# A change to a kernel

A Trainium2 kernel in raw Bass. Each change is traced through the code before it is run; then its result is given, and at the end why.

## The inputs

From the reference program:

~~~python
kernel_name = 'mk_sandwich_d1_jaxref_r8_4e29d8'
~~~

The reference program's inputs, by name, type and shape:

~~~text
L0_attn_x: float32 [16, 512, 128]
L0_attn_ln_w: float32 [4, 128]
L0_attn_ln_b: float32 [4, 128]
L0_attn_log_dt: float32 [4, 128]
L0_attn_A_re_log: float32 [4, 128, 32]
L0_attn_A_im: float32 [4, 128, 32]
L0_attn_C_re: float32 [4, 128, 32]
L0_attn_C_im: float32 [4, 128, 32]
L0_attn_D_skip: float32 [4, 128]
L0_attn_W_out: float32 [4, 256, 128]
L0_attn_b_out: float32 [4, 256]
L0_ffn_w1: float32 [8, 512, 128]
L0_ffn_w2: float32 [8, 128, 256]
L0_ffn_router_w: float32 [8, 128]
~~~

## The kernel

This version passes the check below. Parts that the changes do not touch are left out, as marked.

~~~python
import concourse.bass as bass
from concourse import mybir
from contextlib import ExitStack
P = 128
NL, H, N = 4, 128, 32
B, L = 16, 512
J = L // P
TILES = J * B
CHUNK = 16
CHUNKS = TILES // CHUNK
PART = 8
NORMS = TILES // PART
QUADS = TILES // 4
# ... lines 14 to 17 left out
UNITS = [range(q, q + 2) for q in range(0, QUADS - 2, 2)] + [range(QUADS - 2, QUADS - 1), range(QUADS - 1, QUADS)]
E, I = 8, 256
# ... lines 20 to 25 left out
XTS = [2 * P * tiles // XP + E for tiles in SEG_TILES]
FIRSTS = [sum(XTS[:g]) for g in range(SEGS)]
EXPERT_TILES = sum(XTS)
MOST_X = max(XTS)
UNROLL = 8
RING = 8
NA, NB = 16, 32
GROUP = 4
GROUPS = H // GROUP
SLOTS = 12
TOEP_SLOTS = SLOTS + 3
WORK_SLOTS = 8
SUM_GROUP, TURN_GROUP, BIAS_LAG = 5, 9, 11
KPAD = 128
KROW = KPAD + L
# ... lines 41 to 49 left out
TWO_PI = 6.283185307179586
TWO_PI_HI = 6.28125
TWO_PI_LO = TWO_PI - TWO_PI_HI
Z_SCALE = 1024.0
K_SCALE = 8192.0
W_SCALE = 256.0
# ... lines 56 to 61 stand in the diff
        self.eng, self.sem, self.base, self.n = eng, sem, base, 0
    def done(self, ins):
        ins.then_inc(self.sem, 1)
        self.n += 1
    def after(self):
        self.eng.wait_ge(self.sem, self.base + self.n)
def n_at(n):
    return n if isinstance(n, int) else EXPERT_TILES // 2
def tile_steps(eng, step):
    def straight(n, new_turn=False):
        step(n, n % RING, lambda o, d: (n + o) // d, new_turn)
    turns = (EXPERT_TILES - 1 - 6) // UNROLL
# ... lines 74 to 80 left out
def build(nc, x, a_re_log, a_im, c_re, c_im, log_dt, d_skip, ln_w, ln_b, w_out, b_rows, w1, w2, router, out):
    kd = nc.dram_tensor("kernels_dram", [NL, H, KROW, 2], F16)
# ... lines 83 to 85 left out
    with ctx:
        def sb(name, shape):
            return ctx.enter_context(nc.sbuf_tensor(name, shape, F32))
        def sem(name):
            return ctx.enter_context(nc.semaphore(name))
        psum = ctx.enter_context(nc.psum_tensor("bank", [P, 8, 512], F32))
        bank = [psum[:, i, :] for i in range(8)]
        hres = sb("hres", [P, TILES, H])
# ... lines 94 to 100 left out
        toep_flat = toep[:, 0:WORK_SLOTS].rearrange("p s g l -> p (s g l)")
# ... lines 102 to 112 left out
        mean_of, rstd_of, shift_of = (sb(name, [P, CHUNKS, CHUNK]) for name in ("mean_of", "rstd_of", "shift_of"))
# ... lines 114 to 116 left out
        ident = sb("ident", [P, P])
        wo_cur = sb("wo_cur", [P, 2 * H])
        w_cur = sb("w_cur", [P, H])
# ... lines 120 to 130 left out
        half_pi = sb("half_pi", [P, 1])
        def shift_part(p):
            return shift_of[:, p // 2, p % 2 * PART:(p % 2 + 1) * PART]
        def mean_part(p):
            return mean_of[:, p // 2, p % 2 * PART:(p % 2 + 1) * PART]
        def rstd_part(p):
            return rstd_of[:, p // 2, p % 2 * PART:(p % 2 + 1) * PART]
        def var_part(p):
            return var[:, p % 2 * PART:(p % 2 + 1) * PART]
        def gate_of(q):
            return psum[:, q % 2 * 2:q % 2 * 2 + 2, :].rearrange("p b (t n) -> p (b t) n", t=2)[:, :, H:2 * H]
        def value_of(q):
            return psum[:, q % 2 * 2:q % 2 * 2 + 2, :].rearrange("p b (t n) -> p (b t) n", t=2)[:, :, 0:H]
        def tiles_of(buf, quads):
            return buf[:, :, :].rearrange("p c t -> p (c t)")[:, quads[0] * 4:(quads[-1] + 1) * 4]
        par = ln_tmp[:, 4:12, :]
# ... lines 147 to 153 stand in the diff
        q_im = big(zbuf, H * NB, NB)
        ybuf_flat = toep[:, WORK_SLOTS:SLOTS].rearrange("p s g l -> p (s g l)")
# ... lines 156 to 169 stand in the diff
                     for half in (ln_tmp, sm) for at in range(0, CHUNK, 4)]
        unit_bufs = [ln_tmp[:, at:at + 4, :] for at in range(0, CHUNK, 4)]
        k_row = ln_tmp[:, 0:4, :].rearrange("p a h -> p (a h)")
        k_pair = k_row.bitcast(F16).rearrange("p (l k) -> p l k", k=2)
        k_sum = ln_tmp[:, 4:8, :].rearrange("p a h -> p (a h)")
        y_bias = ln_tmp[:, :, :].rearrange("p a h -> p (a h)").rearrange("p (j h t) -> p j h t", j=J, t=4)
        wo = sm[:, 12:14, :].rearrange("p a h -> p (a h)")
        b_rest = [sm[0:3, 2 * k:2 * k + 2, :].rearrange("p a h -> p (a h)") for k in range(3)]
        b_piece = sm[0:3, 6:9, :].rearrange("p a h -> p (a h)").bitcast(BF16).rearrange("p (k n) -> p k n", k=3)
        router_sb = sb("router_sb", [P, E])
# ... lines 180 to 210 left out
        n_tiles, ends, base = (part(E) for _ in range(3))
# ... lines 212 to 226 left out
        s_const, s_iota, s_sel = sem("const_ready"), sem("iota_ready"), sem("sel_ready")
        s_dve, s_lay_dve = sem("dve_steps"), sem("layer_dve_steps")
        s_act, s_wo = sem("act_steps"), sem("wo_ready")
        s_w_in, s_wo_in = sem("norm_weight_loaded"), sem("out_weights_loaded")
        s_k_row, s_k_sum, s_yb_ps, s_yb = (sem("k_row_loaded"), sem("k_sum_ready"),
                                                     sem("y_bias_psum"), sem("y_bias_ready"))
# ... lines 233 to 241 stand in the diff
        s_blk0 = sem("blk_zeroed")
        s_same0, s_same, s_bound_in, s_bound, s_pw, s_pwT, s_unscale = (
            sem("same_layer_zeroed"), sem("same_layer_ready"), sem("bound_terms"), sem("bound_psum"),
            sem("unscale_rows"), sem("unscale_psum"), sem("unscale_ready"))
# ... lines 246 to 252 stand in the diff
        s_yT, s_gelu, s_w, s_glu_in = sem("yT_done"), sem("gelu_done"), sem("w_done"), sem("glu_in")
        s_glu, s_hadd = sem("glu_done"), sem("h_added")
        s_x2, s_z2, s_z2T, s_z2sb = sem("x_reloaded"), sem("z2_ready"), sem("z2T_psum"), sem("z2T_ready")
        s_x1, s_bn2, s_z2_in, s_lead, s_lexp, s_weight = (sem("x1_ready"), sem("z2_stats_done"), sem("z2_norm_in"),
                                                         sem("logits_less_top"), sem("logits_exp"), sem("token_weights"))
# ... lines 258 to 261 left out
        s_scat = [sem(f"scattered{c}") for c in range(CHUNKS)]
        s_gath = [sem(f"gathered{p}") for p in range(NORMS)]
# ... lines 264 to 270 left out
        s_h_in, s_h = sem("first_norm_in"), sem("h_ready")
        s_res, s_out = sem("result_ready"), sem("out_stored")
        glu16 = glu_work.rearrange("p a b n -> p (a b n)").bitcast(F16).rearrange("p (s g l k) -> p s g l k", s=2, g=GROUP, k=2)
        def toep_slot(g):
            s = g % TOEP_SLOTS
            if s < SLOTS:
                return toep16[:, s]
            return glu16[:, s - SLOTS] if s < SLOTS + 2 else toep_last[:, :, :].bitcast(F16).rearrange("p g (l k) -> p g l k", k=2)
        block = ctx.enter_context(nc.Block())
        @block.sync
        def _(sp):
            sp.dma_start(par[:, 0, :], a_re_log).then_inc(s_par, 16)
            for layer in range(NL):
                sp.dma_start(par[layer * N:(layer + 1) * N, 1, :],
                             bass.AP(log_dt.tensor, layer * H, [[0, N], [1, H]])).then_inc(s_par, 16)
# ... lines 286 to 288 left out
            for k, row_of in ((7, d_skip),):
                for layer in range(NL):
                    sp.dma_start(par[layer * N:(layer + 1) * N, k, :],
                                 bass.AP(row_of.tensor, layer * H, [[0, N], [1, H]])).then_inc(s_scale, 16)
            sp.dma_start(hres[:, :, :], x).then_inc(s_x, 16)
            sp.dma_start(lnb[:, :], ln_b).then_inc(s_wts, 16)
            sp.dma_start(w_cur[:, :], bass.AP(ln_w.tensor, 0, [[0, P], [1, H]])).then_inc(s_w_in, 16)
            sp.dma_start(router_sb[:, :], router).then_inc(s_wts, 16)
            sp.wait_ge(s_const, 1)
            sp.dma_start(kd[:, :, 0:KPAD, :].rearrange("l h k i -> h l (k i)"),
                         zeros.bitcast(F16)).then_inc(s_kz, 16)
            for g in range(SEGS):
# ... lines 301 to 333 stand in the diff
            sp.wait_ge(s_bu, NL)
            sp.wait_ge(s_wo, 2 * NL)
            sp.dma_start(stage[0], w1[:, 0:E // 2, :]).then_inc(s_ew[0], 16)
            last_in_ybuf = max(g for g in range(GROUPS) if WORK_SLOTS <= g % TOEP_SLOTS < SLOTS)
            sp.wait_ge(s_conv, GROUPS + (NL - 1) * GROUPS + last_in_ybuf + 1)
            sp.dma_start(ybuf[:, :, :], x).then_inc(s_x2, 16)
            sp.wait_ge(s_conv, GROUPS + NL * GROUPS)
# ... lines 341 to 359 left out
            for g in range(SEGS):
                first, xt = FIRSTS[g], XTS[g]
# ... lines 362 to 380 left out
            for p in range(NORMS):
                tiles = slice(p * PART, (p + 1) * PART)
                sp.wait_ge(s_res, p + 1)
                sp.dma_start(out[:, tiles, :], hres[:, tiles, :]).then_inc(s_out, 16)
            sp.wait_ge(s_out, 16 * NORMS)
        @block.gpsimd
        def _(pool):
# ... lines 388 to 399 stand in the diff
                rows = slice(layer * N, (layer + 1) * N)
                nc.gpsimd.memset(same_layer[rows, rows], 1.0).then_inc(s_same, 1)
            pool.wait_ge(s_same, NL)
            pool.wait_ge(s_sel, 3)
            nc.gpsimd.affine_select(out=ident[:, :], in_=ident[:, :], compare_op=ALU.not_equal, fill=1.0,
# ... lines 405 to 428 stand in the diff
            def moments_of(steps, quads, stats, sums, diff, m2, s_in):
                n = len(quads) * 4
                first = quads[0] % 4 * 4
                at = slice(first, first + n)
                mean_u, rstd_u, shift_u = (tiles_of(buf, quads) for buf in (mean_of, rstd_of, shift_of))
                steps.done(G.tensor_tensor(sums[:, at, :], stats[:, at, 1:3], stats[:, at, 4:6], ALU.add))
                steps.done(G.tensor_tensor(diff[:, at], stats[:, at, 1], stats[:, at, 4], ALU.subtract))
                steps.after()
                steps.done(G.tensor_tensor(diff[:, at], diff[:, at], diff[:, at], ALU.mult))
                steps.done(G.tensor_scalar(m2[:, at], sums[:, at, 1], 4.0 / H, 4.0 * EPS, ALU.mult, ALU.add))
# ... lines 439 to 445 left out
            def weigh(layer):
                pool.wait_ge(s_w_in, (layer + 1) * 16)
                for g in range(GROUPS - 2):
                    pool.wait_ge(s_y, 4 + layer * GROUPS + g + 1)
# ... lines 450 to 460 left out
            pool.wait_ge(s_conv, GROUPS + NL * GROUPS)
            nc.gpsimd.iota(rank, pattern=[[-1, E]], base=E, channel_multiplier=0,
                           allow_small_or_imprecise_dtypes=True).then_inc(s_mc, 1)
            nc.gpsimd.iota(tile_no, pattern=[[1, MOST_X]], base=0, channel_multiplier=0,
                           allow_small_or_imprecise_dtypes=True).then_inc(s_mc, 1)
# ... lines 466 to 468 left out
            nc.gpsimd.affine_select(out=below, in_=all_ones, compare_op=ALU.is_gt, fill=0.0,
                                    base=0, pattern=[[1, P]], channel_multiplier=-1).then_inc(s_mc, 1)
# ... lines 471 to 493 left out
            def gather(p, k, at=0, n=PART, last_tile=None):
# ... lines 495 to 498 left out
                for t in range(p * PART + at, p * PART + at + n):
                    if last_tile is not None:
                        after_a_tile(last_tile)
                    nc.gpsimd.indirect_dma_start(
                        out=y_of(k, t)[:, 0, :], out_offset=None, in_=y_sorted[g][:, :],
                        in_offset=bass.IndirectOffsetOnAxis(ap=slot[:, k, t:t + 1], axis=0)).then_inc(s_gath[p], 16)
# ... lines 505 to 524 left out
            for p in range(NORMS - 2, NORMS):
                for k in range(2):
                    for at_t in range(0, PART, 4):
                        gather(p, k, at_t, 4)
                        if r < NORMS - 2:
                            last_root(r)
                            r += 1
            for r in range(NORMS - 2, NORMS):
                last_root(r)
        @block.scalar
        def _(act):
            A = nc.scalar.activation
            act.wait_ge(s_par, 16 * (4 + NL))
            A(sm[:, 0, :], par[:, 1, :], ACT.Exp).then_inc(s_exp1, 1)
# ... lines 539 to 581 stand in the diff
            act.wait_ge(s_unscale, 1)
            def normalize(q, base, unit, by_dve):
                act.wait_ge(s_norm_in, unit)
                if q >= len(norm_bufs):
                    act.wait_ge(s_z, base * QUADS + q - len(norm_bufs) + 1)
                rstd_q, shift_q = tiles_of(rstd_of, [q]), tiles_of(shift_of, [q])
                for k in range(4 - by_dve):
                    A(norm_bufs[q % len(norm_bufs)][:, :, k], hres[:, q * 4 + k, :], ACT.Identity,
                      scale=rstd_q[:, k:k + 1], bias=shift_q[:, k:k + 1]).then_inc(s_norm, 1)
            def high_part(q, base, norms, norms_dve, scale=2.0 * Z_SCALE):
                act.wait_ge(s_norm, norms)
                act.wait_ge(s_norm_dve, norms_dve)
                A(z_conv[:, q, :, :, 0], norm_bufs[q % len(norm_bufs)], ACT.Copy, scale=scale).then_inc(s_z1, 1)
# ... lines 595 to 600 left out
            def in_conv(layer):
                A(b_cur[:, :], lnb[:, bass.ds(layer, 1)], ACT.Copy, scale=Z_SCALE).then_inc(s_cur, 1)
                A(unscale_cur[:, :], unscale[:, bass.ds(layer, 1)], ACT.Copy).then_inc(s_cur, 1)
                act.wait_ge(s_yb_ps, layer + 1)
                A(y_bias.rearrange("p j h t -> p (j h) t"), bank[4].unsqueeze(2).to_broadcast([P, J * H, 4]), ACT.Copy).then_inc(s_yb, 1)
                act.wait_ge(s_wo_in, (layer + 1) * 16)
                for half, scale in ((0, 0.5), (1, 1.0)):
                    cols = slice(half * H, (half + 1) * H)
                    A(wo_cur[:, cols], wo[:, cols], ACT.Copy, scale=scale).then_inc(s_wo, 1)
                act.wait_ge(s_cur, (layer + 1) * 2)
            def glu_parts(layer):
                def gelu(q):
# ... lines 613 to 615 left out
                    A(g_act[:, q % 2, :, :], back, ACT.Gelu_apprx_tanh, scale=unscale_cur[:, 0:1]).then_inc(s_gelu, 1)
                def tanh(q):
                    act.wait_ge(s_w, layer * QUADS + q + 1)
                    act.wait_ge(s_glu, layer * QUADS + q + 1)
                    A(g_tanh[:, q % 2], gate_of(q), ACT.Tanh, scale=0.5).then_inc(s_glu_in, 1)
                return gelu, tanh
            with act.Fori(0, NL - 1) as layer:
# ... lines 623 to 625 left out
                def normalize_q(q):
                    unit = [q in quads for quads in UNITS].index(True)
# ... lines 628 to 646 left out
            def high_weights(i):
                act.wait_ge(s_ew[i], 16)
                if i == 0:
                    act.wait_ge(s_conv, GROUPS + NL * GROUPS)
                A(pair_of[i][:, 0], stage[i], ACT.Copy, scale=W_SCALE).then_inc(s_whi, 1)
            def normalize_h(q):
                act.wait_ge(s_norm_in, CHUNKS + (NL - 1) * len(UNITS) + q // 2 + 1)
# ... lines 654 to 656 left out
                for k in range(4):
                    A(unit_bufs[q % len(unit_bufs)][:, k, :], hres[:, q * 4 + k, :], ACT.Identity,
                      scale=rstd_q[:, k:k + 1], bias=shift_q[:, k:k + 1]).then_inc(s_norm, 1)
            def normalize_z2(q):
                act.wait_ge(s_z2_in, q // 2 + 1)
                rstd_q, shift_q = tiles_of(rstd_of, [q]), tiles_of(shift_of, [q])
                for k in range(4):
                    A(ybuf[:, q * 4 + k, :], hres[:, q * 4 + k, :], ACT.Identity,
                      scale=rstd_q[:, k:k + 1], bias=shift_q[:, k:k + 1]).then_inc(s_z2, 1)
            def z2T_copy(q):
                act.wait_ge(s_z2T, q + 1)
                A(z2T[:, q % 2, :], bank[4], ACT.Copy).then_inc(s_z2sb, 1)
# ... lines 669 to 682 left out
            A(logits, logits, ACT.Exp, scale=2.0).then_inc(s_lexp, 1)
            A(top[:, 1, :], top[:, 1, :], ACT.Exp, scale=2.0).then_inc(s_lexp, 1)
            def xT_high(n, k):
# ... lines 686 to 688 left out
                A(xT[:, k % 2, 0:XP], bank[k % 2][:, 0:XP], ACT.Copy, scale=2.0 * Z_SCALE).then_inc(s_xThi, 1)
            def step(n, k, div):
                if n_at(n) < EXPERT_TILES - 1:
                    xT_high(n + 1, k + 1)
                if n_at(n) < EXPERT_TILES:
                    act.wait_ge(s_hid, n + 1)
                    A(gate_act[:, k % 2, :], bank[2 + k % 2 * 2][:, :], ACT.Silu,
                      scale=1.0 / (Z_SCALE * W_SCALE)).then_inc(s_silu, 1)
                if n_at(n) >= 2:
# ... lines 698 to 702 left out
                    A(y_tile[:, m, :], bank[6 + m % 2][:, 0:2 * H], ACT.Copy,
                      scale=1.0 / (I_SCALE * W_SCALE)).then_inc(s_yout, 1)
                if n_at(n) < EXPERT_TILES:
                    act.wait_ge(s_inner, n + 1)
                    A(inner16[:, k % 4, 0, :], inner[:, k % 2, :], ACT.Copy,
                      scale=I_SCALE / (Z_SCALE * W_SCALE)).then_inc(s_ihi, 1)
            xT_high(0, 0)
            tile_steps(act, lambda n, k, div, _: step(n, k, div))
            for p in range(NORMS + 2):
                if p < NORMS:
                    if p == 0:
                        act.wait_ge(s_weight, 2)
                    act.wait_ge(s_gath[p], 16 * 2 * PART)
                    for t in range(PART):
                        y1 = y_of(0, p * PART, PART)[:, t, :]
                        A(y1, y1, ACT.Copy, scale=weight[:, 0, p * PART + t:p * PART + t + 1]).then_inc(s_w1y, 1)
                if p > 1:
                    act.wait_ge(s_last_in, p - 1)
                    for t in range(PART):
                        y1 = y_of(0, (p - 2) * PART, PART)[:, t, :]
                        A(y1, y1, ACT.Identity, scale=rstd_part(p - 2)[:, t:t + 1],
                          bias=shift_part(p - 2)[:, t:t + 1]).then_inc(s_last, 1)
        @block.tensor
        def _(pe):
            MM = nc.tensor.matmul
            pe.wait_ge(s_same, NL)
            pe.wait_ge(s_bound_in, 1)
            MM(bank[2][:, 0:H], same_layer, sm[:, 0, :], start=True, stop=True).then_inc(s_bound, 1)
            pe.wait_ge(s_pw, 1)
            nc.tensor.transpose(bank[3][:, 0:P], sm[:, 0, :], ident[:, :]).then_inc(s_pwT, 1)
            pe.wait_ge(s_sel, 5)
            pe.sem_inc(s_kps, 2)
            pe.wait_ge(s_dpad, 1)
            pe.wait_ge(s_qready, 2)
            with pe.Fori(0, 4) as g2:
                for s in range(2):
                    pe.wait_ge(s_blk, (g2 * 2 + s + 1) * 2 * NL)
                    pe.wait_ge(s_ksb, g2 * 2 + s + 1)
                    MM(bank[s][0:NL * NA, :], d_sel[:, :, :].rearrange("p l a -> p (l a)"),
                       d_row[:, bass.ds((g2 * 2 + s) * 16, 16), :], start=True, stop=False)
                    for c in range(16):
                        for k, q in ((0, q_re), (1, q_im)):
                            last = MM(bank[s][0:NL * NA, c * NB:(c + 1) * NB],
                                      cp_blk[:, s, k, c, :, :].rearrange("p l a -> p (l a)"),
                                      q[:, bass.ds((g2 * 2 + s) * 16 + c, 1), :].rearrange("p a b -> p (a b)"),
                                      start=False, stop=(c == 15 and k == 1))
                    last.then_inc(s_kps, 1)
            pe.wait_ge(s_ones, 1)
            pe.sem_inc(s_conv, GROUPS)
            pe.wait_ge(s_wts, 16 * 2)
            def convolve(layer):
                pe.wait_ge(s_z, (layer + 1) * QUADS)
                for g in range(GROUPS):
                    users = len(range(g % TOEP_SLOTS, GROUPS, TOEP_SLOTS))
                    pe.wait_ge(s_toep[g % TOEP_SLOTS], (layer * users + g // TOEP_SLOTS + 1) * 16)
                    pe.wait_ge(s_y, layer * GROUPS + g + 1)
# ... lines 759 to 765 left out
                    last.then_inc(s_conv, 1)
# ... lines 767 to 771 left out
                pe.wait_ge(s_yfull, (layer + 1) * GROUPS)
# ... lines 773 to 861 left out
            def step(n, k, div, new_turn):
# ... lines 863 to 878 left out
                if n_at(n) >= 2:
# ... lines 880 to 886 left out
                    for t in range(2):
                        for piece in range(I // P):
                            for i, (px, pw) in enumerate(PARTS):
                                at_tok = piece * XP + t * P
                                last = MM(bank[6 + m % 2][:, t * H:(t + 1) * H], inner16[:, m % 4, px, at_tok:at_tok + P],
                                          w2_row[:, bass.ds(e + (pw * 2 + piece) * H, H)],
# ... lines 893 to 896 left out
        @block.vector
        def _(dve):
            V = nc.vector
            TT, STT, TS = V.tensor_tensor, V.scalar_tensor_tensor, V.tensor_scalar
# ... lines 901 to 918 stand in the diff
                if tiles is not None:
                    for k in range(CHUNK):
                        sp.done(V.bn_stats(stats[:, k, :], tiles(k)))
                sp.after()
                sp.done(TT(mean, stats[:, at, 1], stats[:, at, 4], ALU.add))
                sp.done(TT(diff[:, at], stats[:, at, 1], stats[:, at, 4], ALU.subtract))
                sp.done(TT(m2[:, at], stats[:, at, 2], stats[:, at, 5], ALU.add))
                sp.after()
                sp.done(TS(mean, mean, 0.5, None, ALU.mult))
                sp.done(STT(diff[:, at], diff[:, at], 0.25 / scale ** 2, diff[:, at], ALU.mult, ALU.mult))
                sp.done(TS(m2[:, at], m2[:, at], 1.0 / H / scale ** 2, EPS / scale ** 2, ALU.mult, ALU.add))
                sp.after()
                if roots is not None:
                    dve.wait_ge(s_rstd, roots)
                TT(var[:, at], m2[:, at], diff[:, at], ALU.add).then_inc(s_var, 1)
            def first_moments(i):
                which, c = FIRST_NORMS[i]
                if which == "h":
                    dve.wait_ge(s_h, (c + 1) * CHUNK)
                moments(st, lambda k: hres[:, c * CHUNK + k, :], mean_of[:, c], i if i > 0 else None,
                        scale=Z_SCALE if which == "h" else 1.0)
            def first_shift(c):
                dve.wait_ge(s_rstd, c + 1)
                STT(shift_of[:, c], mean_of[:, c], -1.0, rstd_of[:, c], ALU.mult, ALU.mult).then_inc(s_h_in, 1)
            st.done(V.memset(d_row, 0.0))
            dve.wait_ge(s_exp1, 2)
# ... lines 945 to 961 stand in the diff
            dve.wait_ge(s_e2, 3)
            st.done(TS(sm[:, 10, :], t, -1.0, 1.0, ALU.mult, ALU.add))
            st.after()
            st.done(V.reciprocal(sm[:, 10, :], sm[:, 10, :]))
            st.after()
            st.done(STT(sm[:, 11, :], t, 2.0, sm[:, 10, :], ALU.mult, ALU.mult))
            st.done(STT(sm[:, 14, :], sin_h, -2.0, sin_h, ALU.mult, ALU.mult))
# ... lines 969 to 1007 left out
            TT(sm[:, 0, :], sm[:, 14, :], sm[:, 15, :], ALU.add).then_inc(s_bound_in, 1)
# ... lines 1009 to 1011 left out
            st.done(TS(sm[:, 10, :], sm[:, 10, :], 1e-30, None, ALU.max))
# ... lines 1013 to 1015 left out
            TS(sm[:, 0, :], sm[:, 10, :], 1.0 / (K_SCALE * Z_SCALE), None, ALU.mult).then_inc(s_pw, 1)
            st.done(V.reciprocal(sm[:, 14, :], sm[:, 10, :]))
            st.after()
            st.done(STT(sm[:, 11, :], sm[:, 14, :], K_SCALE, sm[:, 11, :], ALU.mult, ALU.mult))
            st.done(STT(sm[:, 13, :], sm[:, 14, :], K_SCALE, sm[:, 13, :], ALU.mult, ALU.mult))
# ... lines 1021 to 1039 stand in the diff
                rstd_q, shift_q = tiles_of(rstd_of, [q]), tiles_of(shift_of, [q])
                for k in range(4 - by_dve, 4):
                    TS(norm_bufs[q % len(norm_bufs)][:, :, k], hres[:, q * 4 + k, :], rstd_q[:, k:k + 1],
                       shift_q[:, k:k + 1], ALU.mult, ALU.add).then_inc(s_norm_dve, 1)
            def low_part(q, i, scale=2.0 * Z_SCALE):
                dve.wait_ge(s_z1, i + 1)
                hi, lo = (z_conv[:, q, :, :, k] for k in range(2))
# ... lines 1047 to 1082 stand in the diff
                if q > 1:
                    low_part(q - 2, q - 2, 1.0)
            LAYER_STEPS = 12
            dve.sem_inc(s_y, 4)
            def in_conv(layer):
                sp = Steps(dve, s_lay_dve, layer * LAYER_STEPS)
                def reduce(g):
                    dve.wait_ge(s_conv, GROUPS + layer * GROUPS + g + 1)
                    V.tensor_reduce(y_conv[:, :, g].rearrange("p q c t -> p c q t"),
                                    bank[g % 4][:, :].rearrange("p (c q t k) -> p c q t k", c=GROUP, t=4, k=2),
                                    AX.X, ALU.add).then_inc(s_y, 1)
                def bias(g):
                    if g >= GROUPS - 2:
                        dve.wait_ge(s_w_in, (layer + 1) * 16)
                        dve.wait_ge(s_y, 4 + layer * GROUPS + g + 1)
# ... lines 1098 to 1101 left out
                    else:
                        dve.wait_ge(s_yw, layer * (GROUPS - 2) + g + 1)
# ... lines 1104 to 1106 left out
                    TT(y, y, b, ALU.add).then_inc(s_yfull, 1)
                def kernel_sum():
                    dve.wait_ge(s_k_row, (layer + 1) * 16)
# ... lines 1110 to 1114 left out
                    TS(k_sum, k_sum, b_cur[:, 0:1], None, ALU.mult).then_inc(s_k_sum, 1)
                def bias_rows():
                    dve.wait_ge(s_brow, (layer + 1) * 16)
# ... lines 1118 to 1129 left out
                    STT(bu_cur[:, :], b_piece[:, 2], ident[0:3, 2:3], b_rest[2], ALU.mult, ALU.add).then_inc(s_bu, 1)
# ... lines 1131 to 1148 left out
            def glu_parts(layer):
                def glu(q):
                    dve.wait_ge(s_glu_in, layer * QUADS + q + 1)
                    STT(g_out[:, q % 2], g_tanh[:, q % 2], 1.0, value_of(q), ALU.add, ALU.mult).then_inc(s_glu, 1)
                def residual(q):
                    dve.wait_ge(s_glu, 2 + layer * QUADS + q + 1)
                    h4 = hres[:, q * 4:(q + 1) * 4, :]
                    TT(h4, g_out[:, q % 2], h4, ALU.add).then_inc(s_hadd, 1)
                    dve.wait_ge(s_hadd, layer * QUADS + q + 1)
                    if q >= 4:
                        dve.wait_ge(s_norm_in, CHUNKS + layer * len(UNITS) + unit_of(q - 4) + 1)
                    for k in range(4):
                        V.bn_stats(stats[:, q % 4 * 4 + k, :], hres[:, q * 4 + k, :]).then_inc(s_bn, 1)
                return glu, residual
            with dve.Fori(0, NL - 1) as layer:
                in_conv(layer)
                glu, residual = glu_parts(layer)
                def normalize_q(q):
                    dve.wait_ge(s_norm_in, CHUNKS + layer * len(UNITS) + unit_of(q) + 1)
# ... lines 1168 to 1190 left out
            def add_x(q):
# ... lines 1192 to 1195 left out
                STT(hres[:, tiles, :], unit_bufs[q % len(unit_bufs)], 2.0, ybuf[:, tiles, :], ALU.mult, ALU.add).then_inc(s_x1, 1)
# ... lines 1197 to 1199 left out
                for k in range(4):
                    V.bn_stats(z2_stats[:, q % 4 * 4 + k, :], hres[:, q * 4 + k, :]).then_inc(s_bn2, 1)
            def low_weights(i):
                dve.wait_ge(s_whi, i + 1)
                STT(pair_of[i][:, 1], stage[i], W_SCALE, pair_of[i][:, 0], ALU.mult, ALU.subtract).then_inc(s_wlo, 1)
            def choose(c):
# ... lines 1206 to 1211 left out
                V.tensor_copy(logits[:, tiles, :], bank[5][:, 0:CHUNK * E].rearrange("p (t e) -> p t e", e=E)).then_inc(s_lread, 1)
# ... lines 1213 to 1232 left out
                TT(mask[:, 0:CHUNK], hot_of[:, 0, 0:CHUNK], hot_of[:, 1, 0:CHUNK], ALU.add).then_inc(s_mask, 1)
            def leads():
                TT(logits, logits, top[:, 0, :].unsqueeze(2).to_broadcast([P, TILES, E]), ALU.subtract).then_inc(s_lead, 1)
                TT(top[:, 1, :], top[:, 1, :], top[:, 0, :], ALU.subtract).then_inc(s_lead, 1)
            def token_weights():
# ... lines 1238 to 1240 left out
                V.reciprocal(weight[:, 0, :], total).then_inc(s_weight, 1)
# ... lines 1242 to 1357 left out
~~~

## The check

Each version is built for the chip and then run in the instruction-level simulator with its race detector on. The run must end, and the outputs must be finite and agree with the reference within bounds. A version can fail by a data race, a semaphore race, a deadlock, NaN or inf, wrong values, a read of memory that it has not written, or a refusal by the build. The simulator fills memory that was never written with NaN and refuses most reads of bytes that still belong to an earlier tile.

## Change 1, to the kernel above

~~~diff
--- before.py
+++ after.py
@@ -56,6 +56,7 @@
 I_SCALE = 16.0
 ROUND = 12582912.0
 PI = 3.1415925
+TURN = 6.283185
 FIRST_NORMS = [(which, c) for which in "xh" for c in range(TILES // CHUNK)]
 class Steps:
     def __init__(self, eng, sem, base=0):
@@ -147,7 +148,7 @@
         sm = sb("sm", [P, 16, H])
         d_row = glu_work[:].rearrange("p a b n -> p (a b n)").rearrange("p (h b) -> p h b", h=H)
         d_sel = sb("d_sel", [P, NL, NA])
-        iota = sb("iota", [P, NB + NA])
+        iota = sb("iota", [P, NB])
         def big(buf, at, n):
             return buf[:, at:at + H * n].rearrange("p (h n) -> p h n", h=H)
         q_re = big(zbuf, 0, NB)
@@ -156,14 +157,12 @@
         cp_re = big(ybuf_flat, 0, NA)
         cp_im = big(ybuf_flat, H * NA, NA)
         q_ang = big(ybuf_flat, 2 * H * NA, NB)
-        q_cnt = big(toep_flat, 6 * H * NA, NB)
+        q_mag = big(toep_flat, 6 * H * NA, NB)
         p_ang = big(toep_flat, 0, NA)
         p_cnt = big(toep_flat, H * NA, NA)
         p_mag = big(toep_flat, 2 * H * NA, NA)
         p_sin = big(toep_flat, 3 * H * NA, NA)
-        p_t1 = big(toep_flat, 4 * H * NA, NA)
-        p_t2 = big(toep_flat, 5 * H * NA, NA)
-        cp_blk = toep_flat[:, 6 * H * NA:8 * H * NA].rearrange("p (s k c l a) -> p s k c l a", s=2, k=2, c=16, l=NL)
+        cp_blk = toep_flat[:, 4 * H * NA:6 * H * NA].rearrange("p (s k c l a) -> p s k c l a", s=2, k=2, c=16, l=NL)
         k_sb = q_ang[0:NL * NA].bitcast(F16).rearrange("p h (b k) -> p h b k", k=2)
         zeros = ln_tmp[:, 0:4, :]
         norm_bufs = [half[:, at:at + 4, :].rearrange("p t h -> p (t h)").rearrange("p (h t) -> p h t", t=4)
@@ -233,9 +232,9 @@
         s_brow, s_bu, s_cur = sem("b_row_loaded"), sem("bu_ready"), sem("layer_columns_ready")
         s_yw, s_yfull = sem("y_weighted"), sem("y_biased")
         s_bn, s_moment = sem("bn_stats_done"), sem("moment_steps")
-        s_exp1, s_small, s_pmag, s_pcyc = sem("exp_small"), sem("small_ready"), sem("p_mag_in"), sem("p_cycles")
+        s_exp1, s_small, s_pcyc = sem("exp_small"), sem("small_ready"), sem("p_cycles")
         s_e2 = sem("act_small_done")
-        s_qmag_in, s_pmag_done, s_qmag_done = sem("q_mag_in"), sem("p_mag_done"), sem("q_mag_done")
+        s_pmag_done, s_qmag_done = sem("p_mag_done"), sem("q_mag_done")
         s_qcyc, s_ptrig, s_qtrig = sem("q_cycles"), sem("p_trig"), sem("q_trig")
         s_cp, s_qready, s_dpad = sem("cp_ready"), sem("q_ready"), sem("dpad_ready")
         s_blk, s_kps, s_ksb = sem("blk_staged"), sem("kernel_psum"), sem("kernel_evacuated")
@@ -246,7 +245,7 @@
         s_norm_in, s_norm, s_norm_dve, s_z1 = (sem("norm_in"), sem("normalized"), sem("normalized_by_dve"), sem("z_high"))
         s_ones = sem("ones_ready")
         s_k1 = sem("kernel_high")
-        s_kd, s_kz = sem("kernels_stored"), sem("pad_stored")
+        s_kd0, s_kd, s_kz = sem("first_kernels_stored"), sem("kernels_stored"), sem("pad_stored")
         s_var, s_rstd = sem("ln_var"), sem("ln_rstd")
         s_toep = [sem(f"toep_loaded{s}") for s in range(TOEP_SLOTS)]
         s_z, s_conv, s_y = sem("z_ready"), sem("conv_done"), sem("y_ready")
@@ -301,33 +300,43 @@
                 sp.dma_start(z_sorted[g][:, :].rearrange("(p n k) h -> p n (k h)", p=P, k=4),
                              ln_tmp[:, 0:4, :].rearrange("p a h -> p (a h)").unsqueeze(1)
                              .to_broadcast([P, XTS[g] * XP // P // 4, 4 * H])).then_inc(s_fill, 16)
-            sp.wait_ge(s_ksb, 2 + H // 16)
-            for layer in range(NL):
-                sp.dma_start(kd[layer, :, KPAD:KROW, :].rearrange("h (a b) k -> a h (b k)", b=NB),
-                             k_sb[layer * NA:(layer + 1) * NA].rearrange("p h b k -> p h (b k)")).then_inc(s_kd, 16)
-            sp.wait_ge(s_kd, 16 * NL)
-            sp.wait_ge(s_kz, 16)
-            def load_kernels(layer):
-                for g in range(GROUPS):
-                    s = g % TOEP_SLOTS
-                    if g == TOEP_SLOTS:
-                        sp.wait_ge(s_z, (layer + 1) * QUADS)
-                        sp.dma_start(k_row, bass.AP(kd, layer * (H * KROW * 2) + KPAD * 2, [[KROW * 2, P], [1, 2 * L]])
-                                     .bitcast(F32)).then_inc(s_k_row, 16)
-                        sp.dma_start(wo, bass.AP(w_out.tensor, layer * (2 * H), [[NL * 2 * H, P], [1, 2 * H]])).then_inc(s_wo_in, 16)
-                        sp.dma_start(b_rest[0], bass.AP(b_rows.tensor, layer * (2 * H), [[0, 3], [1, 2 * H]])).then_inc(s_brow, 16)
-                    last_user = g - TOEP_SLOTS if g >= TOEP_SLOTS else max(range(s, GROUPS, TOEP_SLOTS)) - GROUPS
-                    if SLOTS <= g < SLOTS + 2 and not (isinstance(layer, int) and layer == 0):
-                        sp.wait_ge(s_hadd, layer * QUADS)
-                        if g == SLOTS:
-                            sp.dma_start(w_cur[:, :], bass.AP(ln_w.tensor, layer * H, [[0, P], [1, H]])).then_inc(s_w_in, 16)
-                    else:
-                        sp.wait_ge(s_conv, layer * GROUPS + (GROUPS + last_user + 1))
-                    first = KPAD - (P - 1)
-                    src = bass.AP(kd, layer * (H * KROW * 2) + (g * GROUP * KROW + first) * 2,
-                                  [[2, P], [KROW * 2, GROUP], [1, 2 * L]])
-                    sp.dma_start(toep_slot(g).rearrange("p g l k -> p g (l k)"), src).then_inc(s_toep[s], 16)
-            load_kernels(0)
+            def load_group(layer, g):
+                s = g % TOEP_SLOTS
+                if g == TOEP_SLOTS:
+                    sp.wait_ge(s_z, (layer + 1) * QUADS)
+                    sp.dma_start(k_row, bass.AP(kd, layer * (H * KROW * 2) + KPAD * 2, [[KROW * 2, P], [1, 2 * L]])
+                                 .bitcast(F32)).then_inc(s_k_row, 16)
+                    sp.dma_start(wo, bass.AP(w_out.tensor, layer * (2 * H), [[NL * 2 * H, P], [1, 2 * H]])).then_inc(s_wo_in, 16)
+                    sp.dma_start(b_rest[0], bass.AP(b_rows.tensor, layer * (2 * H), [[0, 3], [1, 2 * H]])).then_inc(s_brow, 16)
+                last_user = g - TOEP_SLOTS if g >= TOEP_SLOTS else max(range(s, GROUPS, TOEP_SLOTS)) - GROUPS
+                if SLOTS <= g < SLOTS + 2 and not (isinstance(layer, int) and layer == 0):
+                    sp.wait_ge(s_hadd, layer * QUADS)
+                    if g == SLOTS:
+                        sp.dma_start(w_cur[:, :], bass.AP(ln_w.tensor, layer * H, [[0, P], [1, H]])).then_inc(s_w_in, 16)
+                else:
+                    sp.wait_ge(s_conv, layer * GROUPS + (GROUPS + last_user + 1))
+                first = KPAD - (P - 1)
+                src = bass.AP(kd, layer * (H * KROW * 2) + (g * GROUP * KROW + first) * 2,
+                              [[2, P], [KROW * 2, GROUP], [1, 2 * L]])
+                sp.dma_start(toep_slot(g).rearrange("p g l k -> p g (l k)"), src).then_inc(s_toep[s], 16)
+            def load_kernels(layer, first=0):
+                for g in range(first, GROUPS):
+                    load_group(layer, g)
+            KERNEL_GROUPS = H // 16
+            EARLY = 4
+            for kg in range(KERNEL_GROUPS):
+                sp.wait_ge(s_ksb, 2 + kg + 1)
+                for layer in range(NL):
+                    sp.dma_start(kd[layer, kg * 16:(kg + 1) * 16, KPAD:KROW, :].rearrange("h (a b) k -> a h (b k)", b=NB),
+                                 k_sb[layer * NA:(layer + 1) * NA, kg * 16:(kg + 1) * 16].rearrange("p h b k -> p h (b k)")
+                                 ).then_inc(s_kd0 if kg == 0 else s_kd, 16)
+                if kg == 1:
+                    sp.wait_ge(s_kz, 16)
+                    sp.wait_ge(s_kd0, 16 * NL)
+                    for g in range(EARLY):
+                        load_group(0, g)
+            sp.wait_ge(s_kd, 16 * NL * (KERNEL_GROUPS - 1))
+            load_kernels(0, EARLY)
             with sp.Fori(1, NL - 1) as layer:
                 load_kernels(layer)
             load_kernels(NL - 1)
@@ -388,12 +397,11 @@
             nc.gpsimd.memset(ln_tmp[:, 0:4, :], 0.0).then_inc(s_const, 1)
             nc.gpsimd.iota(iota[:, 0:NB], pattern=[[1, NB]], base=0, channel_multiplier=0,
                            allow_small_or_imprecise_dtypes=True).then_inc(s_iota, 1)
-            nc.gpsimd.iota(iota[:, NB:NB + NA], pattern=[[NB, NA]], base=0, channel_multiplier=0,
-                           allow_small_or_imprecise_dtypes=True).then_inc(s_iota, 1)
             nc.gpsimd.memset(ident[:, :], 0.0).then_inc(s_sel, 1)
             nc.gpsimd.memset(d_sel[:, :, :], 0.0).then_inc(s_sel, 1)
             nc.gpsimd.memset(neg_half[:, :], -0.5).then_inc(s_sel, 1)
             nc.gpsimd.memset(half_pi[:, :], TWO_PI / 4).then_inc(s_iota, 1)
+            nc.gpsimd.memset(cp_blk, 0.0).then_inc(s_blk0, 1)
             nc.gpsimd.memset(same_layer, 0.0).then_inc(s_same0, 1)
             pool.wait_ge(s_same0, 1)
             for layer in range(NL):
@@ -405,24 +413,10 @@
                                     base=0, pattern=[[-1, P]], channel_multiplier=1).then_inc(s_sel, 1)
             nc.gpsimd.affine_select(out=d_sel[:, :, 0:1], in_=d_sel[:, :, 0:1], compare_op=ALU.not_equal, fill=1.0,
                                     base=0, pattern=[[-N, NL], [0, 1]], channel_multiplier=1).then_inc(s_sel, 1)
-            pool.wait_ge(s_small, 1)
-            pool.wait_ge(s_iota, 2)
-            nc.gpsimd.tensor_tensor(p_mag, sm[:, 1, :].unsqueeze(2).to_broadcast([P, H, NA]),
-                                    iota[:, NB:NB + NA].unsqueeze(1).to_broadcast([P, H, NA]), ALU.mult).then_inc(s_pmag, 1)
-            nc.gpsimd.tensor_tensor(q_re, sm[:, 1, :].unsqueeze(2).to_broadcast([P, H, NB]),
-                                    iota[:, 0:NB].unsqueeze(1).to_broadcast([P, H, NB]), ALU.mult).then_inc(s_qmag_in, 1)
             def root(i, rstd=rstd[:, :], var=var[:, :]):
                 pool.wait_ge(s_var, i + 1)
                 nc.gpsimd.tensor_tensor(rstd, var, neg_half[:, 0:var.shape[1]], ALU.pow).then_inc(s_rstd, 1)
-            for i in range(2):
-                root(i, rstd_of[:, FIRST_NORMS[i][1]])
-            pool.wait_ge(s_qmag_done, 1)
-            pool.wait_ge(s_qtrig, 2)
-            nc.gpsimd.tensor_tensor(q_re, q_re, q_cnt, ALU.mult).then_inc(s_qready, 1)
-            nc.gpsimd.tensor_tensor(q_im, q_im, q_cnt, ALU.mult).then_inc(s_qready, 1)
-            pool.wait_ge(s_qready, 2)
-            nc.gpsimd.memset(cp_blk, 0.0).then_inc(s_blk0, 1)
-            for i in range(2, 2 * CHUNKS):
+            for i in range(2 * CHUNKS):
                 root(i, rstd_of[:, FIRST_NORMS[i][1]])
             G = nc.gpsimd
             MOMENT_STEPS = 7 * len(UNITS)
@@ -539,43 +533,59 @@
             A(sm[:, 2, :], par[:, 0, :], ACT.Exp).then_inc(s_exp1, 1)
             act.wait_ge(s_small, 1)
             A(sm[:, 3, :], sm[:, 1, :], ACT.Tanh, scale=0.5).then_inc(s_exp1, 1)
-            act.wait_ge(s_pmag, 1)
-            A(p_mag, p_mag, ACT.Exp).then_inc(s_pmag_done, 1)
-            act.wait_ge(s_qmag_in, 1)
-            act.wait_ge(s_qcyc, 1)
-            A(q_cnt, q_re, ACT.Exp).then_inc(s_qmag_done, 1)
-            act.wait_ge(s_iota, 3)
-            act.wait_ge(s_pcyc, 2)
+            for a in range(NA):
+                A(p_mag[:, :, a], sm[:, 1, :], ACT.Exp, scale=float(NB * a)).then_inc(s_pmag_done, 1)
+            for b in range(NB):
+                A(q_mag[:, :, b], sm[:, 1, :], ACT.Exp, scale=float(b)).then_inc(s_qmag_done, 1)
+            act.wait_ge(s_iota, 2)
+            act.wait_ge(s_pcyc, 1)
             A(sm[:, 5, :], sm[:, 4, :], ACT.Sin).then_inc(s_e2, 1)
             A(sm[:, 6, :], sm[:, 4, :], ACT.Sin, scale=0.5).then_inc(s_e2, 1)
             A(sm[:, 7, :], sm[:, 4, :], ACT.Abs).then_inc(s_act, 1)
-            A(p_sin, p_ang, ACT.Sin).then_inc(s_ptrig, 1)
+            act.wait_ge(s_pcyc, 2)
+            A(p_sin, p_ang, ACT.Sin, scale=-TURN).then_inc(s_ptrig, 1)
+            act.wait_ge(s_act, 1)
+            A(sm[:, 8, :], sm[:, 7, :], ACT.Sin, bias=half_pi[:, 0:1], scale=-1.0).then_inc(s_e2, 1)
             act.wait_ge(s_ptrig, 1)
             A(p_ang, p_ang, ACT.Abs).then_inc(s_act, 1)
             act.wait_ge(s_act, 2)
-            A(sm[:, 8, :], sm[:, 7, :], ACT.Sin, bias=half_pi[:, 0:1], scale=-1.0).then_inc(s_e2, 1)
-            A(p_cnt, p_ang, ACT.Sin, bias=half_pi[:, 0:1], scale=-1.0).then_inc(s_ptrig, 1)
-            act.wait_ge(s_qcyc, 2)
-            A(q_im, q_ang, ACT.Sin, scale=-1.0).then_inc(s_qtrig, 1)
+            A(p_cnt, p_ang, ACT.Sin, bias=half_pi[:, 0:1], scale=-TURN).then_inc(s_ptrig, 1)
+            act.wait_ge(s_qcyc, 1)
+            A(q_im, q_ang, ACT.Sin, scale=TURN).then_inc(s_qtrig, 1)
             act.wait_ge(s_qtrig, 1)
             A(q_ang, q_ang, ACT.Abs).then_inc(s_act, 1)
             act.wait_ge(s_act, 3)
-            act.wait_ge(s_qmag_done, 1)
-            A(q_re, q_ang, ACT.Sin, bias=half_pi[:, 0:1], scale=-1.0).then_inc(s_qtrig, 1)
-            act.wait_ge(s_cp, 1)
-            act.wait_ge(s_blk0, 1)
-            for g in range(H // 16):
+            A(q_re, q_ang, ACT.Sin, bias=half_pi[:, 0:1], scale=-TURN).then_inc(s_qtrig, 1)
+            def block(g):
                 act.wait_ge(s_kps, g + 1)
                 for layer in range(NL):
                     rows = slice(layer * N, (layer + 1) * N)
                     for k, src in ((0, cp_re), (1, cp_im)):
                         A(cp_blk[rows, g % 2, k, :, layer, :], src[rows, g * 16:(g + 1) * 16, :],
                           ACT.Copy).then_inc(s_blk, 1)
-                act.wait_ge(s_h_in, g // 2 + 1)
+            def first_normal(p):
+                act.wait_ge(s_h_in, p // 2 + 1)
                 for k in range(PART):
-                    tile = hres[:, g * PART + k, :]
-                    A(tile, tile, ACT.Identity, scale=rstd_part(g)[:, k:k + 1],
-                      bias=shift_part(g)[:, k:k + 1]).then_inc(s_h, 1)
+                    tile = hres[:, p * PART + k, :]
+                    A(tile, tile, ACT.Identity, scale=rstd_part(p)[:, k:k + 1],
+                      bias=shift_part(p)[:, k:k + 1]).then_inc(s_h, 1)
+            first_normal(0)
+            first_normal(1)
+            act.wait_ge(s_cp, 1)
+            act.wait_ge(s_blk0, 1)
+            for g in range(3):
+                block(g)
+            first_normal(2)
+            block(3)
+            block(4)
+            first_normal(3)
+            block(5)
+            block(6)
+            first_normal(4)
+            block(7)
+            for p in range(5, NORMS):
+                first_normal(p)
+            act.wait_ge(s_kps, 2 + H // 16)
             act.wait_ge(s_wts, 16 * 2)
             act.wait_ge(s_pwT, 1)
             A(unscale[:, :], bank[3][:, 0:P:N], ACT.Copy).then_inc(s_unscale, 1)
@@ -901,18 +911,21 @@
             dve.sem_inc(s_ksb, 2)
             dve.sem_inc(s_glu, 2)
             st = Steps(dve, s_dve)
-            def turns(ang, cnt, after_count=None):
+            def turn_off(out, ang, cnt):
                 st.done(TS(cnt, ang, 1.0 / TWO_PI, ROUND, ALU.mult, ALU.add))
                 st.after()
                 st.done(TS(cnt, cnt, ROUND, None, ALU.subtract))
                 st.after()
-                st.done(STT(ang, cnt, -TWO_PI_HI, ang, ALU.mult, ALU.add))
-                st.after()
-                st.done(STT(ang, cnt, -TWO_PI_LO, ang, ALU.mult, ALU.add))
-                st.after()
-                if after_count is not None:
-                    dve.sem_inc(after_count, 1)
-                return TS(ang, ang, PI, -PI, ALU.min, ALU.max)
+                st.done(STT(out, cnt, -TWO_PI_HI, ang, ALU.mult, ALU.add))
+                st.after()
+                st.done(STT(out, cnt, -TWO_PI_LO, out, ALU.mult, ALU.add))
+                st.after()
+            def part_of_turn(ang, cnt, unit, n):
+                st.done(TT(ang, over(unit, n), iota[:, 0:n].unsqueeze(1).to_broadcast([P, H, n]), ALU.mult))
+                st.after()
+                st.done(TS(cnt, ang, ROUND, None, ALU.add))
+                st.after()
+                return STT(ang, cnt, ROUND, ang, ALU.subtract, ALU.subtract)
             def over(v, n):
                 return v.unsqueeze(2).to_broadcast([P, H, n])
             def moments(sp, tiles, mean=mean[:, :], roots=None, at=slice(0, CHUNK), scale=1.0):
@@ -945,17 +958,19 @@
             STT(sm[:, 1, :], sm[:, 2, :], -1.0, sm[:, 0, :], ALU.mult, ALU.mult).then_inc(s_small, 1)
             st.done(TT(sm[:, 9, :], par[:, 2, :], sm[:, 0, :], ALU.mult))
             st.after()
-            st.done(V.tensor_copy(sm[:, 4, :], sm[:, 9, :]))
-            dve.wait_ge(s_iota, 3)
-            st.done(TT(p_ang, over(sm[:, 9, :], NA), iota[:, NB:NB + NA].unsqueeze(1).to_broadcast([P, H, NA]), ALU.mult))
-            st.done(TT(q_ang, over(sm[:, 9, :], NB), iota[:, 0:NB].unsqueeze(1).to_broadcast([P, H, NB]), ALU.mult))
-            st.after()
-            turns(sm[:, 4, :], sm[:, 10, :]).then_inc(s_pcyc, 1)
-            turns(p_ang, p_cnt).then_inc(s_pcyc, 1)
-            turns(q_ang, q_cnt, s_qcyc).then_inc(s_qcyc, 1)
+            turn_off(sm[:, 11, :], sm[:, 9, :], sm[:, 10, :])
+            TS(sm[:, 4, :], sm[:, 11, :], PI, -PI, ALU.min, ALU.max).then_inc(s_pcyc, 1)
+            st.done(TS(sm[:, 14, :], sm[:, 11, :], 1.0 / TWO_PI, None, ALU.mult))
+            st.done(TS(sm[:, 12, :], sm[:, 11, :], float(NB), None, ALU.mult))
+            st.after()
+            turn_off(sm[:, 13, :], sm[:, 12, :], sm[:, 10, :])
+            st.done(TS(sm[:, 15, :], sm[:, 13, :], 1.0 / TWO_PI, None, ALU.mult))
+            st.after()
+            dve.wait_ge(s_iota, 2)
+            part_of_turn(p_ang, cp_re, sm[:, 15, :], NA).then_inc(s_pcyc, 1)
+            part_of_turn(q_ang, q_re, sm[:, 14, :], NB).then_inc(s_qcyc, 1)
             dve.wait_ge(s_x, 16)
             first_moments(0)
-            first_moments(1)
             t, sin_y, sin_h, cos_y, e_re, e_im = (sm[:, k, :] for k in (3, 5, 6, 8, 12, 13))
             aim = par[:, 2, :]
             dve.wait_ge(s_exp1, 3)
@@ -1021,19 +1036,25 @@
             STT(d_row[:, :, 0:1], sm[:, 14, :].unsqueeze(2), K_SCALE, par[:, 7, :].unsqueeze(2),
                 ALU.mult, ALU.mult).then_inc(s_dpad, 1)
             st.after()
-            dve.wait_ge(s_pmag_done, 1)
+            first_shift(0)
+            dve.wait_ge(s_pmag_done, NA)
             dve.wait_ge(s_ptrig, 2)
             st.done(TT(p_cnt, p_cnt, p_mag, ALU.mult))
             st.done(TT(p_sin, p_sin, p_mag, ALU.mult))
             st.after()
             c_r, c_i = over(sm[:, 11, :], NA), over(sm[:, 13, :], NA)
-            st.done(TT(p_t1, c_r, p_cnt, ALU.mult))
-            st.done(TT(p_t2, c_i, p_sin, ALU.mult))
-            st.done(TT(p_ang, c_r, p_sin, ALU.mult))
+            st.done(TT(cp_re, c_r, p_cnt, ALU.mult))
+            st.done(TT(p_ang, c_i, p_sin, ALU.mult))
+            st.done(TT(cp_im, c_r, p_sin, ALU.mult))
             st.done(TT(p_mag, c_i, p_cnt, ALU.mult))
             st.after()
-            st.done(TT(cp_re, p_t1, p_t2, ALU.subtract))
-            TT(cp_im, p_ang, p_mag, ALU.add).then_inc(s_cp, 1)
+            st.done(TT(cp_re, cp_re, p_ang, ALU.subtract))
+            TT(cp_im, cp_im, p_mag, ALU.add).then_inc(s_cp, 1)
+            st.after()
+            dve.wait_ge(s_qmag_done, NB)
+            dve.wait_ge(s_qtrig, 2)
+            TT(q_re, q_re, q_mag, ALU.mult).then_inc(s_qready, 1)
+            TT(q_im, q_im, q_mag, ALU.mult).then_inc(s_qready, 1)
             def normalize(q, by_dve, z_done):
                 if z_done is not None:
                     dve.wait_ge(s_z, z_done)
@@ -1047,36 +1068,46 @@
                 STT(lo, norm_bufs[q % len(norm_bufs)], scale, hi, ALU.mult, ALU.subtract).then_inc(s_z, 1)
             def row(buf, t):
                 return buf[:, bass.ds(t, 1), :].rearrange("p a h -> p (a h)")
-            dve.wait_ge(s_qtrig, 2)
-            first_shift(0)
-            first_shift(1)
-            for g in range(H // 16):
-                if g in (1, 2):
-                    first_shift(g + 1)
-                if g in (0, 1):
-                    first_moments(2 + g)
-                elif g % 2 == 0:
-                    first_moments(CHUNKS + g // 2 - 1)
+            def evacuate(g):
                 dve.wait_ge(s_kps, 2 + g + 1)
                 k_ps = bank[g % 2][0:NL * NA, :].rearrange("p (c b) -> p c b", b=NB)
                 part = [k_sb[:, g * 16:(g + 1) * 16, :, k] for k in range(2)]
                 V.tensor_copy(part[0], k_ps).then_inc(s_k1, 1)
                 dve.wait_ge(s_k1, g + 1)
                 TT(part[1], k_ps, part[0], ALU.subtract).then_inc(s_ksb, 1)
+            def z_shift(c):
+                dve.wait_ge(s_rstd, CHUNKS + c + 1)
+                STT(shift_of[:, c], mean_of[:, c], -1.0, rstd_of[:, c], ALU.mult, ALU.mult).then_inc(s_norm_in, 1)
+            first_moments(1)
+            evacuate(0)
+            first_shift(1)
+            first_moments(2)
+            evacuate(1)
+            first_shift(2)
+            first_moments(3)
+            evacuate(2)
+            evacuate(3)
+            first_shift(3)
+            first_moments(CHUNKS)
+            evacuate(4)
+            first_moments(CHUNKS + 1)
+            evacuate(5)
+            evacuate(6)
+            evacuate(7)
             V.memset(ones, 1.0).then_inc(s_ones, 1)
             V.memset(one[:, :], 1.0).then_inc(s_ones, 1)
             dve.wait_ge(s_ones, 2)
             dve.wait_ge(s_kz, 16)
             dve.wait_ge(s_fill, 16 * SEGS)
-            dve.wait_ge(s_rstd, 2 * CHUNKS - 1)
-            for c in range(CHUNKS - 1):
-                STT(shift_of[:, c], mean_of[:, c], -1.0, rstd_of[:, c], ALU.mult, ALU.mult).then_inc(s_norm_in, 1)
-            first_moments(2 * CHUNKS - 1)
-            dve.wait_ge(s_rstd, 2 * CHUNKS)
-            STT(shift_of[:, CHUNKS - 1], mean_of[:, CHUNKS - 1], -1.0, rstd_of[:, CHUNKS - 1],
-                ALU.mult, ALU.mult).then_inc(s_norm_in, 1)
+            first_moments(CHUNKS + 2)
+            z_shift(0)
+            z_shift(1)
+            first_moments(CHUNKS + 3)
+            z_shift(2)
             for q in range(QUADS + 2):
                 if q < QUADS:
+                    if q == QUADS - 4:
+                        z_shift(CHUNKS - 1)
                     if q % 4 == 0:
                         dve.wait_ge(s_norm_in, q // 4 + 1)
                     normalize(q, FIRST_DVE_TILES, q - len(norm_bufs) + 1 if q >= len(norm_bufs) else None)
~~~

### Trace

1. The diff, in order.
   - Constants: `TURN = 6.283185`.
   - Buffers: `iota` shrinks to [P, 32]. `q_cnt` becomes `q_mag` (toep_flat, units 6-7 of H*NA). `p_t1` and `p_t2` go. `cp_blk` moves to units 4-5.
   - Semaphores: `s_pmag` and `s_qmag_in` go, `s_kd0` is new.
   - sync: kernel stores become per 16 rows of H, with four early Toeplitz loads.
   - gpsimd: one iota, the products and the q multiplies go; the `cp_blk` memset moves to the front.
   - scalar: exponentials per column, Sin with a scale, `block`/`first_normal` interleaved.
   - vector: `turn_off`, `part_of_turn`, q products, reordered evacuations and shifts.

2. Sizes. With H=128 and NA=16, one unit is 2048 fp32. `toep_flat` holds 8 slots × GROUP 4 × 512 = 16384, which is 8 units. p_ang 0, p_cnt 1, p_mag 2, p_sin 3, cp_blk 4-5, q_mag 6-7 are disjoint. `ybuf_flat` holds 4 slots = 8192: cp_re 0, cp_im 1, q_ang 2-3. cp_blk per partition is 2·2·16·4·16 = 4096, two units.

3. Are the early loads clobbering live data? `load_group(0, g)` for g=0..3 writes slots 0-3, each 2048 fp32, so units 0-3: p_ang, p_cnt, p_mag, p_sin. Their last readers are the DVE products and `TT(cp_im, cp_im, p_mag, ALU.add)`, before `s_cp`. sync has waited `s_ksb >= 4`, meaning evacuate(1), after PE used cp_blk, after `s_cp`. The final DVE `cp_re` subtract is followed by `st.after()`, and evacuate follows that. The loads avoid cp_blk in slots 4-5 and q_mag in 6-7.

4. The load gate. At g=0, last_user = max(range(0,32,15)) − 32 = 30−32 = −2, giving `s_conv >= 31`; g=1 gives 31−32 = −1, so 32; g=2 has last user 17, so 18. PE does `pe.sem_inc(s_conv, GROUPS)` only after its eight kernel groups and `s_ones`. So g=0 waits for that increment, but sync sits inside the kg loop at kg=1. PE's groups depend on `s_ksb` from DVE and `s_blk` from ACT, neither on sync's later stores. `s_ones` comes from DVE after evacuate(7), without `s_kd`. So it is no cycle; the early loads merely become late.

5. Which rows do these loads read? g=0..3 read H rows 0-15, all in kg=0, stored under `s_kd0 >= 64`. The window starts at KPAD−127+p and spans 512, ending at 1+127+512 = 640 = KROW. The pad is covered by `s_kz`. Later loads wait `s_kd >= 16·4·7`, matching seven groups; every wait is the full total, so partial counts cannot meet it.

6. k_sb aliases q_ang partitions 0-63 and q_ang's last reader is ACT's `A(q_re, q_ang, ACT.Sin …)`, second `s_qtrig` increment. DVE waits `s_qtrig >= 2` before q products, ahead of evacuate(0).

7. Does load_kernels(0, 4) at slots 8-11 overwrite cp_re, cp_im and k_sb? The stores from k_sb finish before (`s_kd` full, `s_kd0` full). The ACT copies of cp_re feed `s_blk`, which PE waits before `s_conv`; the gate covers them. q_mag at slots 6-7 is read before `s_qready`, on which PE waited. glu_work as d_row: read by PE before `s_conv`. The slots 12-13 branch for layer 0 takes the `s_conv` wait.

8. cp_blk memset. It now runs early on gpsimd over units 4-5, with no earlier writer in the printed lines; ACT waits `s_blk0` before block(0). The memset is of the whole view, a contiguous range.

9. ACT exponentials. `p_mag[:, :, a]` reads sm[1] after `s_small`. scale=NB·a = 480 max, one increment per column; DVE waits NA and NB totals. Writes go to distinct columns. `A(sm[:, 3, :], …Tanh)` precedes and is unchanged. The former magnitude was iota·sm1 with iota p = 32·a, the same value.

10. Signs. `part_of_turn` returns STT (cnt − ROUND) − ang, i.e. rounded − angle = −fraction, since cnt = ang + ROUND. For p, Sin scale −TURN gives sin(+θ). The old p_sin was sin(ang): agrees. For q, scale TURN gives sin(−θ), as the old scale −1. Cosine: Abs, then bias π/2 − TURN·|f| in [−π/2, π/2]. TURN·0.5 = 3.1415925 equals PI, so Sin stays in range.

11. Unit of p: sm11 = θ reduced, sm12 = 32·sm11, reduced again, divided by 2π: an angle of 32a·θ. Overwriting: sm11-15 are later rewritten by DVE on its own order (`STT(sm[:, 11…`). The first reader of sm15 in `part_of_turn` p and sm14 in q are TTs through `st.done`/`st.after`. The last STT calls lack `st.done` but read only ang, cnt. `STT(ang, cnt, ROUND, ang…)` in place is elementwise. `sm[:, 4, :]` reads sm11 without completion tracking in `st`; the later rewrite of sm11 by DVE, `STT(sm[:, 11, :], t, 2.0, sm[:, 10, :]…)`, follows `s_e2 >= 3`, which follows ACT's `s_pcyc >= 1`. The two `s_pcyc` increments are both DVE, in program order; strict FIFO holds on VectorE, so count 1 means sm4.

12. cp_re as scratch for p's count and q_re for q's. `cp_re` is rewritten at `TT(cp_re, c_r, p_cnt…)` after `s_ptrig >= 2`. Does ACT write q_re while DVE's STT reads it? ACT waits `s_qcyc >= 1`, the STT's own increment. q_re overlies zbuf, d_row overlies glu_work: apart.

13. Does `s_e2` keep three? ACT gives sm5, sm6, then sm8 after `s_act >= 1`. `s_act` 1 is sm7's Abs; the second increment, p_ang's Abs, is issued only after that wait. half_pi: `s_iota` now totals 2, both gpsimd, waits 2.

14. first moments ordering. FIRST_NORMS lists x 0-3 then h 0-3. DVE's `first_moments(i)` with roots=i waits `s_rstd >= i`, protecting `var`; gpsimd roots run in order 0..7. var written i, root i: matched. mean_of[c] for h (index 4) overwrites mean_of[0] after first_shift(0), with `st.after()` waits between; rstd_of[0] is rewritten by root 4 while ACT uses it in first_normal(0/1), but h moments 0 wait `s_h >= 16`, after those reads. shift_of[0] is rewritten at z_shift(0), after.

15. Deadlock between ACT, PE, DVE. ACT: normal 0,1 need first_shift(0), placed before the p products. block(0), block(1) pass on `s_kps` 2 preloaded; block(2) needs `s_kps >= 3`, PE group 0 done, needing no evacuation (`s_ksb` preloaded 2). first_normal(2) needs first_shift(1), after evacuate(0). block(3) needs PE group 1; block(4) group 2, which needs `s_ksb >= 3`, evacuate(0). first_normal(3): shift(1). block(5): group 3 needs evacuate(1). block(6): group 4 needs evacuate(2), blk(4). first_normal(4) needs first_shift(2), after evacuate(1). block(7): group 5 needs evacuate(3). first_normal(5..7) need shift(2), shift(3).

16. DVE meanwhile: first_moments(CHUNKS), h chunk 0, sits after evacuate(3), needs `s_h >= 16`: done before block(0). first_moments(CHUNKS+1) after evacuate(4) needs `s_h >= 32`, first_normal(2),(3): ACT reaches (3) after block(4), needing group 2. Good. evacuate(5..7) need blocks 5-7; first_normal(4) lies before block(7), shift(2) issued. first_moments(CHUNKS+2) needs `s_h >= 48`: normals 4,5. It waits no z work. CHUNKS+3 needs 64: normals 6,7. z_shift(0) needs `s_rstd >= 5`.

17. z_shift: at c=0,1,2 before the q loop and c=3 at q = 12. The loop waits `s_norm_in >= q//4+1` right after. ACT's `normalize` waits the same count. `norm_bufs` overlay ln_tmp and sm; ln_tmp zeros are fenced by `s_kz` and `s_fill`. sm is read by PE transposes (`s_pwT`) and by ACT's exponentials; `s_qmag_done` and PE's `s_pwT` precede PE's kernels. `par` is in ln_tmp, with d_skip read into d_row earlier.

18. PSUM: ACT's unscale now waits `s_kps >= 10` and reads bank[3]; PE's kernel groups use banks 0 and 1, and convolve waits `s_z`. A legality check: `sm[:,14,:]` TS with immediates, STT with float scalars, activation scale as a float: all ordinary. `def block(g)` inside ACT's function shadows `block` locally only.

19. That shadowing deserves a second look: `block = ctx.enter_context(nc.Block())` is in build, while `def block` is local to `def _(act)`; the later decorators `@block.tensor` run in build's scope. Unharmed.

20. Weighing. Every reused region has a fence in the printed lines and the wait graph has no cycle. The riskiest new access is the early Toeplitz load over p_ang to p_sin, closed by `sp.wait_ge(s_conv, …)` and `sp.wait_ge(s_ksb, 2 + kg + 1)`. Residual risk lies in precision of the fractional turns, with |32·sm11| up to about 100 and products up to 16 turns, error near 1e-6 turn, and in the unprinted lines. The forecast is a pass.

Verdict before the run: it passes the check (chance of passing: 73 in 100).

### Result

The version failed with a data race.

~~~text
RaceCondition: Single-core race (core 0)
READ(ident) without proper synchronization with prior op WRITE(ident) which is Pool instruction #18, but this READ is only synchronized with Pool instructions through #17.
Prior Instruction I-993 :  PL TensorScalarAffineSelect out=[dt.float32@ident_set:[[128, 128], [1, 128]]] in=[R[Pool_val_1065353216_994], dt.float32@ident_set:[[128, 128], [1, 128]]] base=0 pattern=[[-1, 128]] channel_multiplier=1 compare_op=AluOpType.not_equal fill_value=nan  update:S[sel_ready]++1
Current Instruction I-3991 :  PE Matmult wait:S[unscale_rows]>=1 out=[dt.float32@bank_set+1536:[[4096, 128], [1, 128]]] in=[dt.float32@ident_set:[[128, 128], [1, 128]], dt.float32@sm_set:[[2048, 128], [1, 128]]] start_tensor_calc=True stop_tensor_calc=True is_transpose=True tile_size=(128, 128) tile_position=(0, 0)  update:S[unscale_psum]++1
~~~

## Trying a fix

The PE transpose (I-3991) reads `ident` after `s_pw >= 1` (`unscale_rows`), while Pool's `affine_select` into `ident` (I-993, Pool #18) signals `s_sel` (`sel_ready`); PE's earlier waits reach Pool only through #17. `pe.wait_ge(s_sel, 5)` stands behind the transpose. Before the change, DVE ran `first_moments(1)` ahead of the `s_pw` increment, and its `s_rstd >= 1` wait came from a Pool root issued behind both selects. The change moves that call after the q products, so the borrowed order is gone. A repair must make PE wait for the select before reading `ident`. Three memsets and two selects make 5, so the existing full-count wait, moved up, serves `ident` and the later `d_sel` read. DVE's printed `ident` use follows root waits and stays ordered.

~~~diff
--- before.py
+++ after.py
@@ -740,6 +740,6 @@
             MM(bank[2][:, 0:H], same_layer, sm[:, 0, :], start=True, stop=True).then_inc(s_bound, 1)
             pe.wait_ge(s_pw, 1)
+            pe.wait_ge(s_sel, 5)
             nc.tensor.transpose(bank[3][:, 0:P], sm[:, 0, :], ident[:, :]).then_inc(s_pwT, 1)
-            pe.wait_ge(s_sel, 5)
             pe.sem_inc(s_kps, 2)
             pe.wait_ge(s_dpad, 1)
~~~

The moved wait needs all five `s_sel` increments, so both selects are complete before the transpose. Pool reaches them behind only its own `s_same0`, `s_same` and `s_sel` waits among the printed lines, so no cycle arises, and no count changes. The remaining risk is a second fault that this race hid: another borrowed order lost with the Pool products, an alias in a left-out line under the early `cp_blk` memset, or the precision of the fractional turns. A pass is likelier than not. Chance of passing: 80 in 100.

The patched version passed the check.

The pass confirms that the moved wait orders the `ident` read; the patched version was not run on a chip. It cures the fault and keeps the whole change. The transpose now also waits for the `d_sel` select, whose overlap with it is given up. One correction: `first_moments(1)` was not the sole borrowed order, since `act.wait_ge(s_pmag, 1)`, which the change deletes, carried the same order through `s_e2`.

## Why change 1 failed

The rule is in the Trainium skill's architecture overview: engines run in parallel and synchronize only through semaphores. A wait that stands after a read does not order that read, whatever its count.

Two detours protected the transpose before the change. One is the root wait that the try names. The other ran through ACT: `act.wait_ge(s_pmag, 1)` and `act.wait_ge(s_qmag_in, 1)` stood before the write of `sm[:, 8, :]`, and DVE waits `s_e2 >= 3` before it signals `s_pw`. The awaited Pool products stood behind both selects. Removing either detour alone would have left the other; the change removed both.

On a chip an early read would give a wrong `unscale`; whether the timing ever permits it was not tested.

The trace in hindsight. No step visited the `ident` operand. Step 1 recorded that gpsimd's products go and that `s_pmag` and `s_qmag_in` go, but never listed what their waits ordered besides the products. Step 14 read the `s_rstd` wait in `first_moments` only as protection for `var`, and did not ask what `s_rstd >= 1` had carried to `s_pw`. Step 17 used "PE's `s_pwT`" as a fence without examining the transpose's other input.

Step 20's "Every reused region has a fence in the printed lines" was too narrow a test: `ident` is not a reused region, yet it had lost its fence. The forecast of a pass was wrong.

The order of PE's printed lines was the clue. Following `s_pw` backwards through `first_moments(0)`, whose `roots` is None, and through `s_e2` reaches no wait on the `affine_select`. The deadlock walk in steps 15 and 16 and the `s_conv` counts in step 4 hold on recount.

To carry over. When a change removes or moves cross-engine work, take each wait that goes with it and list every later consumer that was ordered through it, including unchanged lines on a third engine. Check that the write of each constant, such as an identity matrix, is ordered before its first read by a wait or a chain of waits, and do not count a wait that stands after the read.
